# A change to a kernel

A Trainium2 kernel in raw Bass. Each change is traced through the code before it is run; then its result is given, and at the end why.

## The inputs

From the reference program:

~~~python
kernel_name = 'mk_seq_postln_d1_jaxref_r8_83fcb6'
~~~

The reference program's inputs, by name, type and shape:

~~~text
L0_attn_X: float32 [1, 2048, 256]
L0_attn_Wq: float32 [256, 256]
L0_attn_bq: float32 [256]
L0_attn_Wk: float32 [256, 256]
L0_attn_bk: float32 [256]
L0_attn_Wv: float32 [256, 256]
L0_attn_bv: float32 [256]
L0_attn_Wo: float32 [256, 256]
L0_attn_bo: float32 [256]
L0_ffn_w_gate: int8 [256, 1024]
L0_ffn_w_up: int8 [256, 1024]
L0_ffn_w_down: int8 [1024, 256]
L0_ffn_s_gate: float32 [1024]
L0_ffn_s_up: float32 [1024]
L0_ffn_s_down: float32 [256]
~~~

## The kernel

This version passes the check below. Parts that the changes do not touch are left out, as marked.

~~~python
import math
import numpy as np
import concourse.bass as bass
from concourse import mybir
from contextlib import ExitStack
def layer_program(nc, X, Wq, bq, Wk, bk, Wv, bv, Wo, bo, w_gate, w_up, w_down, s_gate, s_up, s_down, out):
    f32, f32r, bf16 = mybir.dt.float32, mybir.dt.float32r, mybir.dt.bfloat16
    i8, i32 = mybir.dt.int8, mybir.dt.int32
    ALU = mybir.AluOpType
    ACT = mybir.ActivationFunctionType
    AXX = mybir.AxisListType.X
    MAX_ACROSS = bass.bass_isa.ReduceOp.max
    P = 128
    S, HID = X.shape[1], X.shape[2]
    NH = 16
    HD = HID // NH
    INTER = s_gate.shape[0]
    KO = HID // P
    TT = S // P
    CW = 512
    CH = S // CW
    TPC = TT // CH
    MT = INTER // P
    HPB = P // HD
    NQ = 4
    QUADS = NH // NQ
    STEPS = CH * QUADS
    UPS = TT
    UW = CW // HD
    SHIFT_ROWS = 2
    PROD = 1 + SHIFT_ROWS
    ROWS = PROD + 3 * HD
    HALF = 64
    VW = HD + 1
    NSLOT = 2
    HALVES = 6
    RESULTS = 3
    SCALE = float(HD) ** -0.5
    SAFE = 40.0
    EPS = 1e-5
    POLY = dict(a=-1.7910860616458801, b=29.463461117307876, c=366.63643517373805, e=3.375058155969141,
                scale=0.0009381183410730146, d=-0.9116985966799364)
    TO_BITS = SCALE * math.log2(math.e) * 2 ** 23
    LOWEST = -126.0 * 2 ** 23
    FRACTION, ONE, EXPONENT, BIAS = 0x007FFFFF, 0x3F800000, 0x7F800000, 0x40000000
    with ExitStack() as ctx:
        KB = 1024
        arena_at = (nc.sbuf_base + 63) // 64 * 64
        place_at = [arena_at]
        def place(name, shape, dt, at=None):
            size = int(np.prod(shape[1:])) * {f32: 4, f32r: 4, i32: 4, bf16: 2, i8: 1}[dt]
            where = place_at[0] if at is None else at
            if at is None:
                place_at[0] += (size + 63) // 64 * 64
            return nc.alloc_sbuf_tensor_at(name, shape, dt, offset=where)
        def region(size):
            at = place_at[0]
            place_at[0] += size
            return at
        x_tok = place("x_tok", [P, TT, HID], f32)
        at = region((4 + 2 * RESULTS) * KB)
# ... lines 62 to 66 left out
        wo = place("wo", [P, KO, HID], f32)
# ... lines 68 to 92 left out
        at = place_at[0]
# ... lines 94 to 104 left out
        at = region(32 * KB)
        qy = place("qy", [P, CH, KO, 2, CW], f32r, at)
        at = region(48 * KB)
# ... lines 108 to 110 left out
        w_hi = place("w_hi", [P, 2, KO, HID], f32r, at + 32 * KB)
        w_lo = place("w_lo", [P, 2, KO, HID], f32r, at + 36 * KB)
        wg = place("wg", [P, KO, INTER], f32r, at)
        wu = place("wu", [P, KO, INTER], f32r, at + 8 * KB)
        h_hi = place("h_hi", [P, MT, CW], f32r, at + 16 * KB)
        h_lo = place("h_lo", [P, MT, CW], f32r, at + 32 * KB)
        at = region(8 * KB)
        q_slot = [place(f"q_slot{i}", [P, 2, CW], f32r, at + 4 * KB * i) for i in range(NSLOT)]
        h32 = place("h32", [P, 2, CW], f32, at)
        sg = place("sg", [P, 2, CW], f32, at + 4 * KB)
        at = region(33 * KB)
        probs = place("probs", [P, HALVES + 1, 2, CW], f32, at)
        at32 = place("at32", [P, KO, VW, UW], f32, at + 24 * KB)
        attn_q = [place(f"attn_q{i}", [P, HD, UW], f32, at + 29 * KB + 2 * KB * i) for i in range(2)]
        q_tile = place("q_tile", [P, 2, P], f32r, at + 24 * KB)
        row_max = place("row_max", [P, STEPS, NQ * TPC], f32, at + 25 * KB)
        shift_rest = place("shift_rest", [HALF, CW], f32, at + 26 * KB)
        xt_hi = place("xt_hi", [P, KO, S], f32r, at)
        xt_lo = place("xt_lo", [P, KO, S], f32r, at + 16 * KB)
        at_dram = nc.dram_tensor("at_dram", [CH, HD, NH, VW, UW], f32).ap()
        ps = ctx.enter_context(nc.psum_tensor("ps", [P, 8, CW], f32))
        ACC = 6
        def sem(name):
            return ctx.enter_context(nc.semaphore(name))
        x_loaded = [sem(f"x_loaded{c}") for c in range(CH)]
# ... lines 136 to 179 left out
        poly_bits = sem("poly_bits")
        poly_exponent = sem("poly_exponent")
        poly_square = sem("poly_square")
        poly_line = sem("poly_line")
        poly_cube = sem("poly_cube")
        poly_done = sem("poly_done")
        pv_done = sem("pv_done")
        attn_saved = sem("attn_saved")
        at_put = [sem(f"at_put{i}") for i in range(2)]
        at_moved = sem("at_moved")
        den_ready = sem("den_ready")
        attn_scaled = sem("attn_scaled")
        ffn_w_ready = sem("ffn_w_ready")
        bo_added = sem("bo_added")
        wo_psum = sem("wo_psum")
        ln1_sum = sem("ln1_sum")
        ln1_stat = sem("ln1_stat")
        ln1_var = sem("ln1_var")
        ln1_rstd = sem("ln1_rstd")
        ln1_mean = sem("ln1_mean")
        ln1_ready = sem("ln1_ready")
        yt_psum = sem("yt_psum")
        yt_hi_ready = sem("yt_hi_ready")
        yt_ready = sem("yt_ready")
        gate_up_psum = sem("gate_up_psum")
        gate_up_free = sem("gate_up_free")
# ... lines 206 to 230 left out
        FFN_BANK = 7
        LAST = CH - 1
        EVEN = 2
        def out_bank(c, b):
            return FFN_BANK if c < LAST else 1 + 2 * b
        def turn_bank(c, ko):
            return FFN_BANK if c < LAST - 1 else 2 * ko
        def gate_bank(u):
            return u % 2 if u else 4
        def up_bank(u):
            return 2 + u % 2 if u else 5
        QK = [(c, k) for c in range(CH) for k in (0, 2, 1, 3)]
        NQK = len(QK)
        QK_BANKS = 4
        X_BANK = 6
        WARM_BANK, WARM_BEFORE, WARM_BEHIND = 5, 24, 8
        V_BANK = [4, 5, 2, 3, 4, 7, 6, 7]
        V_LATE = 6
        NORM_BANK = [6, 7, 0, 1]
        LAST_SQUARES = NQK - 4
        QUERY = 16 * 2 * NQ
        SHIFT = 16 * NQ
        def loaded(s):
            return QUERY + (s // 2) * (QUERY + SHIFT)
        def keys_of(quad):
            return 16 * 2 * NQ * 2 if quad == 0 else 16 * (2 * NQ + 2)
        def poly_tiles(s):
            return [2, 5, 8, 11, 14] if s <= QUADS else [2, 6, 10, 13]
        def value_order(s):
            behind = ({2: 4, 5: 7, 8: 10, 11: 13, 14: 15} if len(poly_tiles(s)) == 5 else {2: 5, 6: 9, 10: 12, 13: 15})
            late = {behind[kt]: kt for kt in poly_tiles(s)}
            others = [kt for kt in range(UPS) if kt not in poly_tiles(s)]
            return [late[i] if i in late else others.pop(0) for i in range(UPS)]
        def slot_of(g):
            return HALVES if g == HALVES // 2 else (0, 2, 4, 1, 3, 5)[g % HALVES]
        ORDER = [value_order(s) for s in range(STEPS)]
        BY_POLY = [2 * (UPS * s + kt) for s in range(STEPS) for kt in poly_tiles(s)]
        POLY_NO = {g: n for n, g in enumerate(BY_POLY)}
        def poly_products(g):
            s, kt = g // 2 // UPS, g // 2 % UPS
            return UPS * s + ORDER[s].index(kt) + 1
        def products_of(g):
            return g // 2 + 1
        def part_of(c, k, part):
            if k < 2:
                return qy[:, c, k, part, :]
            return k_part[k - 2][:, part, c * CW:(c + 1) * CW]
        @block.sync
        def _(sp):
            def load_weight(i, w):
                sp.dma_start(w_raw[:, i, :].rearrange("p (k n) -> p k n", k=KO),
                             w.rearrange("(k p) n -> p k n", p=P)).then_inc(w_loaded[i], 16)
            def load_x(j):
                for d in range(CH):
                    sp.dma_start(x_tok[UW * d:UW * (d + 1), TPC * j:TPC * (j + 1), :], x_view[j, d]
                                 ).then_inc(x_loaded[j], 16)
            for d in range(2):
                sp.dma_start(x_tok[UW * d:UW * (d + 1), 0:TPC, :], x_view[0, d]).then_inc(x_loaded[0], 16)
            load_weight(1, Wk)
            load_x(1)
# ... lines 291 to 294 left out
            sp.dma_start(bo_b[:], bo.partition_broadcast(P)).then_inc(bo_loaded, 16)
            sp.dma_start(wo[:], Wo.rearrange("(k p) n -> p k n", p=P)).then_inc(w_loaded[3], 16)
            sp.dma_start(sdown_b[:], s_down.partition_broadcast(P)).then_inc(scales_loaded, 16)
            sp.dma_start(sgate_c[:], s_gate.rearrange("(k p) -> p k", p=P),
# ... lines 299 to 301 left out
            def load_q(s, slot, hh, done):
                h, base, c = NQ * (s % QUADS) + hh, HALF * (hh % 2) + PROD, s // QUADS
                row, ko = HD * (h % HPB), h // HPB
                dst, src = q_slot[slot].bitcast(f32), qy.bitcast(f32)
                sp.dma_start(dst[base:base + 2 * HD, hh // 2, :],
                             src[row:row + HD, c, ko, 0:1, :].to_broadcast([HD, 2, CW])
                             ).then_inc(done, 16)
                sp.dma_start(dst[base + 2 * HD:base + 3 * HD, hh // 2, :],
                             src[row:row + HD, c, ko, 1, :]).then_inc(done, 16)
            def load_k(quad, hh, first=0, last=S):
                h, base = NQ * quad + hh, HALF * (hh % 2) + PROD
                row, ko = HD * (h % HPB), h // HPB
                dst, src = k_stack[quad].bitcast(f32), k_part[ko].bitcast(f32)
                sp.dma_start(dst[base:base + 2 * HD, hh // 2, first:last],
                             src[row:row + HD, 0:2, first:last]).then_inc(k_loaded[quad], 16)
                sp.dma_start(dst[base + 2 * HD:base + 3 * HD, hh // 2, first:last],
                             src[row:row + HD, 0, first:last]).then_inc(k_loaded[quad], 16)
            def load_keys(quad):
                ones = k_stack[0].bitcast(f32)
                for half in range(2):
                    at = HALF * half
                    sp.dma_start(k_stack[quad].bitcast(f32)[at:at + PROD, :, :], ones[at:at + PROD, :, :]
                                 ).then_inc(k_loaded[quad], 16)
                for hh in range(NQ):
                    load_k(quad, hh)
            def load_queries(s, slot, done):
                for hh in range(NQ):
                    load_q(s, slot, hh, done)
            def load_shift(s, slot, done):
                for hh in range(NQ):
                    at, row = HALF * (hh % 2) + 1, NQ * s + hh
                    sp.dma_start(q_slot[slot].bitcast(f32)[at:at + SHIFT_ROWS, hh // 2, :],
                                 shift.bitcast(f32)[row:row + 1, :, :]).then_inc(done, 16)
            def move_out(s):
                c = s // QUADS
                for hh in range(NQ):
                    sp.dma_start(at_dram[c, :, NQ * (s % QUADS) + hh, :, :].rearrange("r d u -> d r u"),
                                 attn_q[s % 2][32 * hh:32 * hh + VW, :, :]).then_inc(at_put[s % 2], 16)
            def move_in(c):
                for i in range(2):
                    sp.wait_ge(at_put[i], 16 * NQ * (QUADS // 2) * (c + 1))
                if c:
                    sp.wait_ge(wo_psum, 2 * c)
                for ko in range(KO):
                    sp.dma_start(at32[:, ko, :, :], at_dram[c, HPB * ko:HPB * (ko + 1), :, :, :]
                                 .rearrange("r h d u -> (r h) d u")).then_inc(at_moved, 16)
            def load_last_keys():
                for quad in range(2):
                    sp.wait_ge(k_loaded[quad], keys_of(quad))
                load_keys(3)
# ... lines 352 to 368 left out
            with sp.If(need_exact > 0):
                load_last_keys()
                sp.wait_ge(q_loaded[0], QUERY)
                for s in range(STEPS):
                    if s:
                        sp.wait_ge(gen_max, s * NQ * TPC + 2)
                    load_queries(s, 0, gen_loaded)
                sp.wait_ge(gen_max, STEPS * NQ * TPC + 2)
                load_queries(0, 0, gen_reloaded)
                sp.wait_ge(gen_split, 3)
# ... lines 379 to 381 left out
            for s in range(STEPS):
# ... lines 383 to 388 left out
                if s + NSLOT < STEPS:
                    sp.wait_ge(scores_ready, 2 * UPS * (s + 1))
                    load_queries(s + NSLOT, s % NSLOT, q_loaded[s % NSLOT])
                    load_shift(s + NSLOT, s % NSLOT, q_loaded[s % NSLOT])
# ... lines 393 to 399 left out
            for c in range(LAST):
                sp.wait_ge(ln2_ready, 2 * c + 2)
                for d in range(CH):
                    sp.dma_start(out_view[c, d], out_tmp[UW * d:UW * (d + 1), :, :]).then_inc(stored, 16)
            for i in range(TPC):
                if i < TPC - 1:
# ... lines 406 to 408 left out
                for d in range(CH if i == 0 else 2):
                    sp.dma_start(out_view[LAST, d, :, i, :], out_tmp[UW * d:UW * (d + 1), i, :]).then_inc(stored, 16)
            sp.wait_ge(stored, 16 * CH * (LAST + TPC))
        @block.gpsimd
        def _(pool):
            steps = [0]
            def then(instruction):
                steps[0] += 1
                instruction.then_inc(pool_step, 1)
                pool.wait_ge(pool_step, steps[0])
# ... lines 419 to 424 left out
            nc.gpsimd.affine_select(out=head_sum[:], in_=head_sum[:], compare_op=ALU.is_ge, fill=0.0, base=HD - 1,
                                    pattern=[[HD, 32]], channel_multiplier=-1).then_inc(consts_ready, 1)
            nc.gpsimd.memset(minus_half[:], -0.5).then_inc(warm_ready, 1)
            pool.wait_ge(warm_ready, 1)
            for half in range(2):
                nc.gpsimd.memset(k_stack[0].bitcast(f32)[HALF * half:HALF * half + PROD, :, :], 1.0
                                 ).then_inc(ones_ready, 1)
                pool.wait_ge(ones_ready, half + 1)
            pool.wait_ge(w_ready, 3)
            nc.gpsimd.memset(v_all[:, :, :, HD:VW], 1.0).then_inc(v_ones, 1)
# ... lines 435 to 442 left out
            def ln1_power(c):
                pool.wait_ge(ln1_var, c + 1)
                nc.gpsimd.tensor_tensor(rstd[:, TPC * c:TPC * (c + 1)], var_eps[:], minus_half[:], ALU.pow
                                        ).then_inc(ln1_rstd, 1)
# ... lines 447 to 463 left out
            def tail_add(i):
                pool.wait_ge(tail_scaled, i + 1)
                nc.gpsimd.tensor_tensor(r_tmp[:, i, :], r_tmp[:, i, :], x_by[:, i, LAST, :], ALU.add
                                        ).then_inc(tail_sum, 1)
            def tail_power(i):
                pool.wait_ge(tail_var, i + 1)
                nc.gpsimd.tensor_tensor(rstd[:, i:i + 1], var_eps[:, i:i + 1], minus_half[:, 0:1], ALU.pow
                                        ).then_inc(tail_rstd, 1)
# ... lines 472 to 477 left out
        def _(act):
# ... lines 479 to 488 left out
            def hi_of_w(i):
                act.wait_ge(w_loaded[i], 16)
                nc.scalar.copy(w_hi[:, i, :, :] if i < 2 else wv_hi[:], w_raw[:, i, :].rearrange("p (k n) -> p k n", k=KO)
                               ).then_inc(w_hi_ready, 1)
            def hi_of_x(c):
                for ko in range(KO):
                    t = KO * c + ko
                    act.wait_ge(xt_psum, t + 1)
                    nc.scalar.copy(xt_hi[:, ko, c * CW:(c + 1) * CW], ps[:, X_BANK + ko, :]
                                   ).then_inc(xt_hi_ready, 1)
# ... lines 499 to 517 left out
            for g in range(2 * UPS * STEPS):
# ... lines 519 to 522 left out
                if g >= HALVES and products_of(g - HALVES) > waited:
                    waited = products_of(g - HALVES)
                    act.wait_ge(pv_done, waited)
                nc.scalar.activation(
                    probs[:, slot_of(g), first:2, :].rearrange("p a b -> p (a b)"),
# ... lines 528 to 532 left out
            def h_high(u):
                act.wait_ge(gate_up_free, u + 1)
                nc.scalar.copy(h_hi[:, u % MT, :], h32[:, u % 2, :]).then_inc(h_hi_ready, 1)
            for u in range(CH * MT):
                act.wait_ge(gate_up_psum, u + 1)
                if u >= 2:
                    act.wait_ge(gate_up_free, u - 1)
                nc.scalar.activation(sg[:, u % 2, :], ps[:, gate_bank(u), :], ACT.Silu, scale=sgate_c[:, u % MT:u % MT + 1]
                                     ).then_inc(silu_done, 1)
# ... lines 542 to 546 left out
            def store_half(i):
                for d in range(2, CH):
                    act.dma_start(out_view[LAST, d, :, i, :], out_tmp[UW * d:UW * (d + 1), i, :]).then_inc(stored, 16)
            for i in range(TPC - 1):
                act.wait_ge(tail_mean, i + 1)
# ... lines 552 to 559 left out
        def _(dve):
            steps = [0]
            def then(instruction):
                steps[0] += 1
                instruction.then_inc(dve_step, 1)
                dve.wait_ge(dve_step, steps[0])
# ... lines 566 to 570 left out
            def lo_of_w(i):
                dve.wait_ge(w_hi_ready, i + 1)
                hi, lo = (w_hi[:, i, :, :], w_lo[:, i, :, :]) if i < 2 else (wv_hi[:], wv_lo[:])
                nc.vector.tensor_tensor(lo, w_raw[:, i, :].rearrange("p (k n) -> p k n", k=KO), hi.bitcast(f32),
                                        ALU.subtract).then_inc(w_ready, 1)
            def lo_of_x(c):
                for ko in range(KO):
                    dve.wait_ge(xt_hi_ready, KO * c + ko + 1)
                    nc.vector.tensor_tensor(xt_lo[:, ko, c * CW:(c + 1) * CW], ps[:, X_BANK + ko, :],
                                            xt_hi[:, ko, c * CW:(c + 1) * CW].bitcast(f32), ALU.subtract
                                            ).then_inc(xt_ready, 1)
# ... lines 582 to 599 left out
            def save_v(p):
                dve.wait_ge(v_psum, p + 1)
                nc.vector.tensor_tensor(
                    v_all[:, 2 * p:2 * p + 2, :, 0:HD],
                    ps[:, V_BANK[p], :].rearrange("p (t h d) -> p t h d", t=2, d=HD),
                    bv_b[:].rearrange("p (h d) -> p h d", d=HD).unsqueeze(1).to_broadcast([P, 2, NH, HD]),
                    ALU.add).then_inc(v_ready, 1)
# ... lines 607 to 614 left out
            def write_bound(slot):
                for half in range(2):
                    row = q_slot[slot][HALF * half:HALF * half + 1, :, :]
                    nc.vector.tensor_scalar(row, row.bitcast(f32), bound_neg[HALF * half:HALF * half + 1, 0:1], None,
                                            ALU.add).then_inc(bound_ready, 1)
# ... lines 620 to 627 left out
            with dve.If(need_exact > 0):
# ... lines 629 to 651 left out
                nc.vector.scalar_tensor_tensor(shift_rest[:], turned, -1.0, shift[:, 0, :].bitcast(f32), ALU.mult,
                                               ALU.subtract).then_inc(gen_split, 1)
                dve.wait_ge(gen_split, 2)
                nc.vector.tensor_copy(shift[:, 1, :], shift_rest[:]).then_inc(gen_split, 1)
            for p in range(V_LATE, TT // 2):
                save_v(p)
            def save_attn(s):
                dve.wait_ge(pv_done, UPS * (s + 1))
                if s >= 2:
                    dve.wait_ge(at_put[s % 2], 16 * NQ * (s // 2))
                nc.vector.tensor_copy(attn_q[s % 2][:], ps[:, ACC, :].rearrange("p (u r) -> p r u", r=HD)
                                      ).then_inc(attn_saved, 1)
            def scale_attn(c):
                dve.wait_ge(at_moved, 16 * KO * (c + 1))
                nc.vector.reciprocal(den[:], at32[:, :, HD, :]).then_inc(den_ready, 1)
                dve.wait_ge(den_ready, c + 1)
                nc.vector.tensor_tensor(at32[:, :, 0:HD, :], at32[:, :, 0:HD, :],
                                        den[:].unsqueeze(2).to_broadcast([P, KO, HD, UW]), ALU.mult
                                        ).then_inc(attn_scaled, 1)
            def add_bias(c):
                if c == 0:
                    dve.wait_ge(bo_loaded, 16)
                nc.vector.tensor_tensor(x_by[:, :, c, :], x_by[:, :, c, :],
                                        bo_b[:].unsqueeze(1).to_broadcast([P, TPC, HID]), ALU.add
                                        ).then_inc(bo_added, 1)
            def ln1_add(c, b):
                bank = out_bank(c, b)
                dve.wait_ge(wo_psum, 2 * c + b + 1)
                dve.wait_ge(bo_added, c + 1 if c < LAST else CH)
                nc.vector.tensor_tensor(x_by[:, 2 * b:2 * b + 2, c, :], x_by[:, 2 * b:2 * b + 2, c, :],
                                        ps[:, bank, :].rearrange("p (a b) -> p a b", a=2), ALU.add
                                        ).then_inc(ln1_sum, 1)
            def ln1_stats(c):
                for j in range(TPC):
                    dve.wait_ge(ln1_sum, 2 * c + j // 2 + 1)
                    last = nc.vector.bn_stats(stats[:, TPC * c + j, :], x_by[:, j, c, :])
                last.then_inc(ln1_stat, 1)
            def ln1_variance(c):
                dve.wait_ge(ln1_stat, c + 1)
                for t in range(TPC * c, TPC * (c + 1)):
                    last = nc.vector.bn_aggr(mean_var[:, t, :], stats[:, t, :])
                then(last)
                if c:
                    dve.wait_ge(ln1_rstd, c)
                nc.vector.tensor_scalar(var_eps[:], mean_var[:, TPC * c:TPC * (c + 1), 1], EPS, None, ALU.add
                                        ).then_inc(ln1_var, 1)
            def ln1_scale(c):
                dve.wait_ge(ln1_rstd, c + 1)
                for j in range(TPC):
                    t = TPC * c + j
                    nc.vector.tensor_scalar(x_by[:, j, c, :], x_by[:, j, c, :], mean_var[:, t, 0:1], rstd[:, t:t + 1],
                                            ALU.subtract, ALU.mult).then_inc(ln1_ready, 1)
            def ln1_parts(c, ko):
                bank = turn_bank(c, ko)
                dve.wait_ge(yt_psum, KO * c + ko + 1)
                nc.vector.tensor_copy(qy[:, c, ko, 0, :], ps[:, bank, :]).then_inc(yt_hi_ready, 1)
                dve.wait_ge(yt_hi_ready, KO * c + ko + 1)
                nc.vector.tensor_tensor(qy[:, c, ko, 1, :], ps[:, bank, :], qy[:, c, ko, 0, :].bitcast(f32), ALU.subtract
                                        ).then_inc(yt_ready, 1)
            def exponentials(n):
                g = BY_POLY[n]
                ring, res = g % 3, poly[:, n % RESULTS, :]
                mant_f, bits_f = mant.bitcast(f32), bits.bitcast(f32)
                if n:
                    dve.wait_ge(poly_done, n)
                dve.wait_ge(scores_ready, g + 1)
                nc.vector.tensor_scalar(bits[:], ps[:, 2 * ring, :], TO_BITS, LOWEST, ALU.mult, ALU.max
                                        ).then_inc(poly_read, 1)
                dve.wait_ge(poly_read, n + 1)
                nc.vector.tensor_scalar(mant[:], bits[:], FRACTION, ONE, ALU.bitwise_and, ALU.bitwise_or
                                        ).then_inc(poly_bits, 1)
                dve.wait_ge(poly_bits, n + 1)
                nc.vector.tensor_scalar(bits[:], bits[:], EXPONENT, BIAS, ALU.bitwise_and, ALU.bitwise_xor
                                        ).then_inc(poly_exponent, 1)
                if n >= RESULTS:
                    dve.wait_ge(pv_done, poly_products(BY_POLY[n - RESULTS]))
                nc.vector.scalar_tensor_tensor(res, mant_f[:], POLY["a"], mant_f[:], ALU.add, ALU.mult
                                               ).then_inc(poly_square, 1)
                dve.wait_ge(poly_square, 2 * n + 1)
                nc.vector.tensor_scalar(mant_f[:], mant_f[:], POLY["e"], POLY["scale"], ALU.add, ALU.mult
                                        ).then_inc(poly_line, 1)
                nc.vector.scalar_tensor_tensor(res, res, POLY["b"], res, ALU.add, ALU.mult
                                               ).then_inc(poly_square, 1)
                dve.wait_ge(poly_square, 2 * n + 2)
                dve.wait_ge(poly_line, n + 1)
                nc.vector.scalar_tensor_tensor(res, res, POLY["c"], mant_f[:], ALU.add, ALU.mult
                                               ).then_inc(poly_cube, 1)
                dve.wait_ge(poly_exponent, n + 1)
                dve.wait_ge(poly_cube, n + 1)
                nc.vector.scalar_tensor_tensor(res, res, POLY["d"], bits_f[:], ALU.add, ALU.mult
                                               ).then_inc(poly_done, 1)
            for s in range(STEPS):
                c = s // QUADS - 1
                if s:
                    save_attn(s - 1)
                tiles = [POLY_NO[2 * (UPS * s + kt)] for kt in poly_tiles(s)]
                stage = s % QUADS
                if s < 2:
                    for n in tiles:
                        exponentials(n)
                    continue
                exponentials(tiles[0])
                if c >= 0 and stage == 1:
                    scale_attn(c)
                if c >= 0 and stage == 2:
                    ln1_add(c, 0)
                if c >= 0 and stage == 3:
                    ln1_add(c, 1)
                if c >= 1 and stage == 0:
                    ln1_parts(c - 1, 0)
                exponentials(tiles[1])
                if c >= 0 and stage == 1:
                    add_bias(c)
                if s == STEPS - 2:
                    add_bias(LAST)
                if c >= 0 and stage == 3:
                    ln1_stats(c)
                if c >= 1 and stage == 0:
                    ln1_parts(c - 1, 1)
                exponentials(tiles[2])
                if c >= 0 and stage == 3:
                    ln1_variance(c)
                for n in tiles[3:]:
                    exponentials(n)
                if c >= 0 and stage == 3:
                    ln1_scale(c)
            save_attn(STEPS - 1)
            dve.wait_ge(scales_loaded, 16 * 3)
            def scale_down(c):
                for b in range(2):
                    dve.wait_ge(down_psum, c * TPC + 2 * b + 2)
                    nc.vector.tensor_tensor(r_tmp[:, 2 * b:2 * b + 2, :], ps[:, 4 + 2 * b:6 + 2 * b, 0:HID],
                                            sdown_b[:].unsqueeze(1).to_broadcast([P, 2, HID]), ALU.mult
                                            ).then_inc(down_free, 1)
            def ln2_stats(c, b):
                dve.wait_ge(ln2_sum, c + 1)
                for i in range(2 * b, 2 * b + 2):
                    last = nc.vector.bn_stats(stats[:, i, :], r_tmp[:, i, :])
                last.then_inc(ln2_stat, 1)
            def ln2_variance(c):
                dve.wait_ge(ln2_stat, 2 * c + 2)
                for i in range(TPC):
                    last = nc.vector.bn_aggr(mean_var[:, i, :], stats[:, i, :])
                last.then_inc(ln2_aggr, 1)
                dve.wait_ge(ln2_aggr, c + 1)
                nc.vector.tensor_scalar(var_eps[:], mean_var[:, 0:TPC, 1], EPS, None, ALU.add).then_inc(ln2_var, 1)
            def ln2_scale(c, b):
                dve.wait_ge(ln2_rstd, c + 1)
                if c and b == 0:
                    dve.wait_ge(stored, 16 * CH * c)
                for i in range(2 * b, 2 * b + 2):
                    last = nc.vector.tensor_scalar(out_tmp[:, i, :], r_tmp[:, i, :], mean_var[:, i, 0:1],
                                                   rstd[:, i:i + 1], ALU.subtract, ALU.mult)
                last.then_inc(ln2_ready, 1)
            def h_low(u):
                dve.wait_ge(h_hi_ready, u + 1)
                nc.vector.tensor_tensor(h_lo[:, u % MT, :], h32[:, u % 2, :], h_hi[:, u % MT, :].bitcast(f32),
                                        ALU.subtract).then_inc(h_ready, 1)
            for c in range(CH):
                for m in range(MT):
# ... lines 812 to 820 left out
                    nc.vector.scalar_tensor_tensor(h32[:, u % 2, :], ps[:, up_bank(u), :], sup_c[:, m:m + 1],
                                                   sg[:, u % 2, :], ALU.mult, ALU.mult).then_inc(gate_up_free, 1)
                    if m:
                        h_low(u - 1)
                    if m == MT - 1:
                        h_low(u)
                    if c and m in (2, 3):
                        ln2_stats(c - 1, m - 2)
                    if c and m == 4:
                        ln2_variance(c - 1)
                    if c and m in (5, 6):
                        ln2_scale(c - 1, m - 5)
                if c == 0:
                    ln1_parts(LAST - 1, 0)
                    ln1_parts(LAST - 1, 1)
                    scale_attn(LAST)
                if c == 1:
                    ln1_stats(LAST)
                    ln1_variance(LAST)
                    ln1_scale(LAST)
                if c == 2:
                    ln1_parts(LAST, 0)
                    ln1_parts(LAST, 1)
            def tail_scale(i):
                dve.wait_ge(down_psum, LAST * TPC + i + 1)
                nc.vector.tensor_tensor(r_tmp[:, i, :], ps[:, 4 + i, 0:HID], sdown_b[:], ALU.mult
                                        ).then_inc(tail_scaled, 1)
            def tail_stats(i):
                dve.wait_ge(tail_sum, i + 1)
                nc.vector.bn_stats(stats[:, i, :], r_tmp[:, i, :]).then_inc(tail_stat, 1)
                dve.wait_ge(tail_stat, i + 1)
                nc.vector.bn_aggr(mean_var[:, i, :], stats[:, i, :]).then_inc(tail_aggr, 1)
                dve.wait_ge(tail_aggr, i + 1)
                nc.vector.tensor_scalar(var_eps[:, i:i + 1], mean_var[:, i, 1:2], EPS, None, ALU.add
                                        ).then_inc(tail_var, 1)
            def tail_mean_of(i):
                dve.wait_ge(tail_rstd, i + 1)
                nc.vector.scalar_tensor_tensor(neg_mean[:, i:i + 1], mean_var[:, i, 0:1], -1.0, rstd[:, i:i + 1],
                                               ALU.mult, ALU.mult).then_inc(tail_mean, 1)
# ... lines 860 to 873 left out
            nc.vector.tensor_scalar(out_tmp[:, i, :], r_tmp[:, i, :], mean_var[:, i, 0:1], rstd[:, i:i + 1],
                                    ALU.subtract, ALU.mult).then_inc(tail_ready, 1)
        @block.tensor
        def _(pe):
            def keep_busy(count):
                for _ in range(count):
                    nc.tensor.transpose(ps[:, WARM_BANK, 0:P], ident[:], ident[:])
# ... lines 881 to 883 left out
            def turn_x(j):
                pe.wait_ge(x_loaded[j], 16 * CH)
                if j:
                    pe.wait_ge(xt_ready, KO * j)
                for ko in range(KO):
                    turned = ps[:, X_BANK + ko, :].rearrange("p (d c u) -> p c d u", c=CH, u=UW)
                    for c in range(CH):
                        last = nc.tensor.transpose(turned[:, c, :, :], x_by[:, j, c, ko * P:(ko + 1) * P], ident[:])
                    last.then_inc(xt_psum, 1)
            turn_x(0)
            keep_busy(WARM_BEHIND)
            def products(dst, hi_w, lo_w, hi_x, lo_x, first=False):
                terms = [(w, x, ko) for w, x in ((hi_w, hi_x), (hi_w, lo_x), (lo_w, hi_x)) for ko in range(KO)]
                for n, (w, x, ko) in enumerate(terms):
                    if first and n == KO:
                        pe.wait_ge(xt_ready, KO)
                        pe.wait_ge(w_ready, 1)
                    last = nc.tensor.matmul(dst, w(ko), x(ko), start=(n == 0), stop=(n == len(terms) - 1))
                return last
# ... lines 903 to 918 left out
            def norms(n):
                k = QK[NQK - 4 + n][1]
                pe.wait_ge(squares_act, n + 1)
                pe.wait_ge(squares_pool, LAST_SQUARES - 3 + n)
                if n >= 2:
                    pe.wait_ge(lo_ready, NQK - 5 + n)
                for c in range(CH):
                    last = nc.tensor.matmul(ps[32 * c:32 * c + 32, NORM_BANK[n], :], head_sum[:],
                                            squares[:, k, c * CW:(c + 1) * CW], start=True, stop=True)
                if n % 2:
                    last.then_inc(norms_psum, 1)
# ... lines 930 to 955 left out
            with pe.If(need_exact > 0):
# ... lines 957 to 963 left out
                with pe.Fori(0, CH) as c:
                    for quad in range(QUADS):
                        with pe.Fori(0, TPC) as t:
                            pe.wait_ge(gen_tile, ((c * QUADS + quad) * TPC + t) * 2 + 2)
                            for hh in range(NQ):
                                base, p = HALF * (hh % 2), hh // 2
                                pe.wait_ge(gen_max, ((c * QUADS + quad) * TPC + t) * NQ + hh + 1)
                                for b in range(CH):
                                    last = nc.tensor.matmul(ps[:, 4 * (hh % 2) + b, :],
# ... lines 973 to 975 left out
                                last.then_inc(gen_scores, 1)
                pe.wait_ge(gen_max, STEPS * NQ * TPC + 2)
                for t in range(TPC):
                    nc.tensor.transpose(ps[0:HALF, 0, t * P:(t + 1) * P],
# ... lines 980 to 983 left out
            def scores(g):
                u, p = g // 2, g % 2
                s, kt, ring = u // UPS, u % UPS, g % 3
                slot = s % NSLOT
                if kt == 0 and p == 0:
                    pe.wait_ge(q_loaded[slot], loaded(s))
                    if s < QUADS:
                        pe.wait_ge(k_loaded[s], keys_of(s))
                    if s == 0:
                        pe.wait_ge(ones_ready, 2)
                    if s < NSLOT:
                        pe.wait_ge(bound_ready, 2 * (s + 1))
                if g == 0:
                    pe.wait_ge(norms_ready, 2)
                elif g < 3:
                    pe.wait_ge(v_ready, 3 + g)
                else:
                    pe.wait_ge(exp_done, g - 2)
                    if g - 3 in POLY_NO:
                        pe.wait_ge(poly_read, POLY_NO[g - 3] + 1)
                for half in range(2):
                    base = HALF * half
                    last = nc.tensor.matmul(ps[:, 2 * ring + half, :],
                                            k_stack[s % QUADS][base:base + ROWS, p, kt * P:(kt + 1) * P],
                                            q_slot[slot][base:base + ROWS, p, :], start=True, stop=True)
                last.then_inc(scores_ready, 1)
            def prob_times_v(u):
                s, kt = u // UPS, u % UPS
                if u == 0:
                    pe.wait_ge(v_ones, 1)
                    pe.wait_ge(v_ready, V_LATE + 1)
                elif u == 2 * (V_LATE + 1):
                    pe.wait_ge(v_ready, TT // 2)
                elif kt == 0:
                    pe.wait_ge(attn_saved, s)
                tiles = [ORDER[s][kt], kt, kt, kt]
                pairs = [2 * (UPS * s + tiles[hh]) + hh // 2 for hh in range(NQ)]
                pe.wait_ge(exp_done, 1 + max(pairs[i] for i in range(NQ) if i or pairs[0] not in POLY_NO))
                if pairs[0] in POLY_NO:
                    pe.wait_ge(poly_done, POLY_NO[pairs[0]] + 1)
                for hh in range(NQ):
                    g = pairs[hh]
                    if hh == 0 and g in POLY_NO:
                        prob = poly[:, POLY_NO[g] % RESULTS, :]
                    else:
                        prob = probs[:, slot_of(g), hh % 2, :]
                    last = nc.tensor.matmul(ps[32 * hh:32 * hh + VW, ACC, :],
                                            v_all[:, tiles[hh], NQ * (s % QUADS) + hh, :],
                                            prob, start=(kt == 0), stop=(kt == TT - 1))
                last.then_inc(pv_done, 1)
            def project_out(c, j):
                if j == 0:
                    pe.wait_ge(attn_scaled, c + 1)
                if c == 0 and j == 0:
                    pe.wait_ge(w_loaded[3], 16)
                if j == 0 and c == LAST:
                    pe.wait_ge(gate_up_free, MT)
                elif j == 0 and c:
                    pe.wait_ge(yt_ready, KO * c)
                if j == 2 and c < LAST:
                    pe.wait_ge(ln1_sum, 2 * c + 1)
                half = j % 2
                dst = ps[:, out_bank(c, j // 2), half * HID:(half + 1) * HID]
                for ko in range(KO):
                    if c < LAST:
                        for d in range(CH):
                            last = nc.tensor.matmul(dst[UW * d:UW * (d + 1), :], at32[:, ko, CH * j + d, :],
                                                    wo[:, ko, :], start=(ko == 0), stop=(ko == KO - 1))
                    else:
                        last = nc.tensor.matmul(dst, at32[:, ko, CH * j:CH * (j + 1), :].rearrange("p d u -> p (d u)"),
                                                wo[:, ko, :], start=(ko == 0), stop=(ko == KO - 1))
                if half:
                    last.then_inc(wo_psum, 1)
            def turn_y(c, ko):
                bank = turn_bank(c, ko)
                if ko == 0 and c >= LAST - 1:
                    pe.wait_ge(gate_up_free, MT - 1 if c < LAST else 3 * MT - 1)
                if ko == 0:
                    pe.wait_ge(ln1_ready, TPC * (c + 1))
                elif c < LAST - 1:
                    pe.wait_ge(yt_ready, KO * c + 1)
                for j in range(TPC):
                    last = nc.tensor.transpose(ps[:, bank, j * P:(j + 1) * P], x_by[:, j, c, ko * P:(ko + 1) * P],
                                               ident[:])
                last.then_inc(yt_psum, 1)
            UNITS = UPS * STEPS
            for u in range(UNITS):
                scores(2 * u)
                scores(2 * u + 1)
                if u < 2:
                    project_v(V_LATE + u)
                if u >= 2:
                    prob_times_v(u - 2)
                s, kt = u // UPS, u % UPS
                c, stage = s // QUADS - 1, s % QUADS
                if c >= 0 and stage in (1, 2) and kt in (8, 15):
                    project_out(c, 2 * (stage - 1) + kt // 15)
                if c >= 1 and stage == 0 and kt in (3, 8):
                    turn_y(c - 1, kt // 8)
            def gate_up(u):
                c, m = u // MT, u % MT
                for w, bank in ((wg, gate_bank(u)), (wu, up_bank(u))):
                    for ko in range(KO):
                        for part in range(2):
                            last = nc.tensor.matmul(ps[:, bank, :], w[:, ko, m * P:(m + 1) * P], qy[:, c, ko, part, :],
                                                    start=(ko == 0 and part == 0), stop=(ko == KO - 1 and part == 1))
                last.then_inc(gate_up_psum, 1)
            pe.wait_ge(ffn_w_ready, 2)
            pe.wait_ge(yt_ready, KO)
# ... lines 1093 to 1096 left out
            def down(u):
                c, m = u // MT, u % MT
                pe.wait_ge(h_ready, u + 1)
                if u == 0:
                    pe.wait_ge(ffn_w_ready, 3)
                    pe.wait_ge(attn_saved, STEPS)
                if m == 0 and c:
                    pe.wait_ge(down_free, 2 * c)
                for i in range(TPC):
                    last = down_tile(m, i)
                    if m == MT - 1:
                        last.then_inc(down_psum, 1)
            def down_tile(m, i):
                for j, h in enumerate((h_hi, h_lo)):
                    last = nc.tensor.matmul(ps[:, 4 + i, 0:HID], h[:, m, i * P:(i + 1) * P], wd[:, m, :],
                                            start=(m == 0 and j == 0), stop=(m == MT - 1 and j == 1))
                return last
            for u in range(CH * MT):
                c, m = u // MT, u % MT
                if u == MT:
                    for j in range(TPC):
                        project_out(LAST, j)
                if u == MT + 1:
                    pe.wait_ge(ln1_sum, 2 * CH)
                if m == 0 and c:
                    pe.wait_ge(yt_ready, KO * (CH if c == LAST else LAST))
                if m == 0 and c < LAST:
                    pe.wait_ge(yt_ready, KO * (c + 1))
                if u >= 2:
                    pe.wait_ge(gate_up_free, u - 1)
                if u:
                    gate_up(u)
                if m == MT - 1 and c in (0, LAST - 1):
                    turn_y(LAST if c else LAST - 1, 0)
# ... lines 1131 to 1145 left out
_INS = ['L0_attn_X', 'L0_attn_Wq', 'L0_attn_bq', 'L0_attn_Wk', 'L0_attn_bk', 'L0_attn_Wv', 'L0_attn_bv', 'L0_attn_Wo',
        'L0_attn_bo', 'L0_ffn_w_gate', 'L0_ffn_w_up', 'L0_ffn_w_down', 'L0_ffn_s_gate', 'L0_ffn_s_up', 'L0_ffn_s_down']
def kernel(**inputs):
# ... lines 1149 to 1152 left out
    for name in _INS:
# ... lines 1154 to 1157 left out
        args.append(nc.dram_tensor(f"in_{name}", a.shape, mybir.dt.from_np(a.dtype), kind="ExternalInput").ap())
    shape = np.shape(inputs['L0_attn_X'])
    args.append(nc.dram_tensor("out_0", shape, mybir.dt.float32, kind="ExternalOutput").ap())
# ... lines 1161 to 1164 left out
~~~

## The check

Each version is built for the chip and then run in the instruction-level simulator with its race detector on. The run must end, and the outputs must be finite and agree with the reference within bounds. A version can fail by a data race, a semaphore race, a deadlock, NaN or inf, wrong values, a read of memory that it has not written, or a refusal by the build. The simulator fills memory that was never written with NaN and refuses most reads of bytes that still belong to an earlier tile.

## Change 1, to the kernel above

~~~diff
--- before.py
+++ after.py
@@ -120,6 +120,10 @@
         sg = place("sg", [P, 2, CW], f32, at + 4 * KB)
         at = region(33 * KB)
         probs = place("probs", [P, HALVES + 1, 2, CW], f32, at)
+        at_hi = place("at_hi", [P, KO, HD, UW], f32r, at)
+        at_lo = place("at_lo", [P, KO, HD, UW], f32r, at + 4 * KB)
+        wo_hi = place("wo_hi", [P, KO, HID], f32r, at + 8 * KB)
+        wo_lo = place("wo_lo", [P, KO, HID], f32r, at + 10 * KB)
         at32 = place("at32", [P, KO, VW, UW], f32, at + 24 * KB)
         attn_q = [place(f"attn_q{i}", [P, HD, UW], f32, at + 29 * KB + 2 * KB * i) for i in range(2)]
         q_tile = place("q_tile", [P, 2, P], f32r, at + 24 * KB)
@@ -189,6 +193,8 @@
         at_moved = sem("at_moved")
         den_ready = sem("den_ready")
         attn_scaled = sem("attn_scaled")
+        out_hi_ready = sem("out_hi_ready")
+        out_ready = sem("out_ready")
         ffn_w_ready = sem("ffn_w_ready")
         bo_added = sem("bo_added")
         wo_psum = sem("wo_psum")
@@ -255,7 +261,7 @@
         def keys_of(quad):
             return 16 * 2 * NQ * 2 if quad == 0 else 16 * (2 * NQ + 2)
         def poly_tiles(s):
-            return [2, 5, 8, 11, 14] if s <= QUADS else [2, 6, 10, 13]
+            return [2, 5, 8, 11, 14] if s <= QUADS or s % QUADS == QUADS - 1 and s < STEPS - 1 else [2, 6, 10, 13]
         def value_order(s):
             behind = ({2: 4, 5: 7, 8: 10, 11: 13, 14: 15} if len(poly_tiles(s)) == 5 else {2: 5, 6: 9, 10: 12, 13: 15})
             late = {behind[kt]: kt for kt in poly_tiles(s)}
@@ -668,6 +674,16 @@
                 nc.vector.tensor_tensor(at32[:, :, 0:HD, :], at32[:, :, 0:HD, :],
                                         den[:].unsqueeze(2).to_broadcast([P, KO, HD, UW]), ALU.mult
                                         ).then_inc(attn_scaled, 1)
+            def split_out():
+                dve.wait_ge(pv_done, UPS * STEPS)
+                nc.vector.tensor_copy(wo_hi[:], wo[:]).then_inc(out_hi_ready, 1)
+                dve.wait_ge(attn_scaled, CH)
+                nc.vector.tensor_copy(at_hi[:], at32[:, :, 0:HD, :]).then_inc(out_hi_ready, 1)
+                dve.wait_ge(out_hi_ready, 1)
+                nc.vector.tensor_tensor(wo_lo[:], wo[:], wo_hi[:].bitcast(f32), ALU.subtract).then_inc(out_ready, 1)
+                dve.wait_ge(out_hi_ready, 2)
+                nc.vector.tensor_tensor(at_lo[:], at32[:, :, 0:HD, :], at_hi[:].bitcast(f32), ALU.subtract
+                                        ).then_inc(out_ready, 1)
             def add_bias(c):
                 if c == 0:
                     dve.wait_ge(bo_loaded, 16)
@@ -751,12 +767,8 @@
                         exponentials(n)
                     continue
                 exponentials(tiles[0])
-                if c >= 0 and stage == 1:
+                if c == 0 and stage == 1:
                     scale_attn(c)
-                if c >= 0 and stage == 2:
-                    ln1_add(c, 0)
-                if c >= 0 and stage == 3:
-                    ln1_add(c, 1)
                 if c >= 1 and stage == 0:
                     ln1_parts(c - 1, 0)
                 exponentials(tiles[1])
@@ -765,16 +777,22 @@
                 if s == STEPS - 2:
                     add_bias(LAST)
                 if c >= 0 and stage == 3:
-                    ln1_stats(c)
+                    ln1_scale(c)
                 if c >= 1 and stage == 0:
                     ln1_parts(c - 1, 1)
                 exponentials(tiles[2])
-                if c >= 0 and stage == 3:
+                if c >= 0 and stage == 2:
+                    ln1_add(c, 1)
+                exponentials(tiles[3])
+                if c >= 0 and stage == 2:
+                    ln1_stats(c)
                     ln1_variance(c)
-                for n in tiles[3:]:
+                if c >= 1 and stage == 0:
+                    scale_attn(c)
+                if c >= 0 and stage == 1:
+                    ln1_add(c, 0)
+                for n in tiles[4:]:
                     exponentials(n)
-                if c >= 0 and stage == 3:
-                    ln1_scale(c)
             save_attn(STEPS - 1)
             dve.wait_ge(scales_loaded, 16 * 3)
             def scale_down(c):
@@ -834,6 +852,7 @@
                     ln1_parts(LAST - 1, 0)
                     ln1_parts(LAST - 1, 1)
                     scale_attn(LAST)
+                    split_out()
                 if c == 1:
                     ln1_stats(LAST)
                     ln1_variance(LAST)
@@ -1036,24 +1055,30 @@
                     pe.wait_ge(attn_scaled, c + 1)
                 if c == 0 and j == 0:
                     pe.wait_ge(w_loaded[3], 16)
-                if j == 0 and c == LAST:
-                    pe.wait_ge(gate_up_free, MT)
-                elif j == 0 and c:
+                elif j == 0:
                     pe.wait_ge(yt_ready, KO * c)
-                if j == 2 and c < LAST:
+                if j == 2:
                     pe.wait_ge(ln1_sum, 2 * c + 1)
                 half = j % 2
                 dst = ps[:, out_bank(c, j // 2), half * HID:(half + 1) * HID]
                 for ko in range(KO):
-                    if c < LAST:
-                        for d in range(CH):
-                            last = nc.tensor.matmul(dst[UW * d:UW * (d + 1), :], at32[:, ko, CH * j + d, :],
-                                                    wo[:, ko, :], start=(ko == 0), stop=(ko == KO - 1))
-                    else:
-                        last = nc.tensor.matmul(dst, at32[:, ko, CH * j:CH * (j + 1), :].rearrange("p d u -> p (d u)"),
-                                                wo[:, ko, :], start=(ko == 0), stop=(ko == KO - 1))
+                    for d in range(CH):
+                        last = nc.tensor.matmul(dst[UW * d:UW * (d + 1), :], at32[:, ko, CH * j + d, :], wo[:, ko, :],
+                                                start=(ko == 0), stop=(ko == KO - 1))
                 if half:
                     last.then_inc(wo_psum, 1)
+            def project_last():
+                pe.wait_ge(out_ready, 2)
+                pe.wait_ge(gate_up_free, MT)
+                terms = [(x, w, ko) for x, w in ((at_hi, wo_hi), (at_lo, wo_hi), (at_hi, wo_lo)) for ko in range(KO)]
+                for j in range(TPC):
+                    half = j % 2
+                    for n, (x, w, ko) in enumerate(terms):
+                        last = nc.tensor.matmul(ps[:, out_bank(LAST, j // 2), half * HID:(half + 1) * HID],
+                                                x[:, ko, CH * j:CH * (j + 1), :].rearrange("p d u -> p (d u)"),
+                                                w[:, ko, :], start=(n == 0), stop=(n == len(terms) - 1))
+                    if half:
+                        last.then_inc(wo_psum, 1)
             def turn_y(c, ko):
                 bank = turn_bank(c, ko)
                 if ko == 0 and c >= LAST - 1:
@@ -1066,6 +1091,7 @@
                     last = nc.tensor.transpose(ps[:, bank, j * P:(j + 1) * P], x_by[:, j, c, ko * P:(ko + 1) * P],
                                                ident[:])
                 last.then_inc(yt_psum, 1)
+            OUT_AT = [(1, 8), (1, 12), (2, 1), (2, 8)], [(1, 3), (1, 10), (2, 1), (2, 8)]
             UNITS = UPS * STEPS
             for u in range(UNITS):
                 scores(2 * u)
@@ -1076,8 +1102,8 @@
                     prob_times_v(u - 2)
                 s, kt = u // UPS, u % UPS
                 c, stage = s // QUADS - 1, s % QUADS
-                if c >= 0 and stage in (1, 2) and kt in (8, 15):
-                    project_out(c, 2 * (stage - 1) + kt // 15)
+                if c >= 0 and (stage, kt) in OUT_AT[c > 0]:
+                    project_out(c, OUT_AT[c > 0].index((stage, kt)))
                 if c >= 1 and stage == 0 and kt in (3, 8):
                     turn_y(c - 1, kt // 8)
             def gate_up(u):
@@ -1114,8 +1140,7 @@
             for u in range(CH * MT):
                 c, m = u // MT, u % MT
                 if u == MT:
-                    for j in range(TPC):
-                        project_out(LAST, j)
+                    project_last()
                 if u == MT + 1:
                     pe.wait_ge(ln1_sum, 2 * CH)
                 if m == 0 and c:
~~~

### Trace

1. Hunks in order.
- New f32r views `at_hi`, `at_lo`, `wo_hi`, `wo_lo` at offsets 0, 4, 8 and 10 KB of the `probs` region.
- New semaphores `out_hi_ready`, `out_ready`.
- `poly_tiles` gives five tiles for more steps.
- New DVE `split_out`.
- In the DVE step loop, `scale_attn`, `ln1_add`, `ln1_stats`, `ln1_variance` and `ln1_scale` move.
- `split_out()` follows `scale_attn(LAST)`.
- `project_out` loses its LAST branch, and PE `project_last` replaces it.
- `OUT_AT` sets new unit positions, and the call sites change with it.

2. Sizes. Two halves of HID fill 512 columns, so HID=256, KO=2, HD=16. `V_BANK` has 8 entries, so TT=16, S=2048, CH=4, TPC=4, UPS=16, STEPS=16, UW=32, VW=17, LAST=3. `wg` takes 8 KB, so INTER=1024 and MT=8.

3. Do the new views fit? `at_hi` is 2·16·32·4 = 4096 bytes (0 to 4 KB) and `at_lo` is 4 to 8 KB. `wo_hi` is 2·256·4 = 2048 bytes (8 to 10 KB) and `wo_lo` is 10 to 12 KB. `at32` starts at 24 KB and takes 4352 bytes; `attn_q` starts at 29 KB. The views overlap only `probs` slots 0 to 2 and the early `xt_hi`. No region grows.

4. Can `split_out` overwrite live `probs`? It begins with `dve.wait_ge(pv_done, UPS * STEPS)`, 256. The last product, u=255, waits for `exp_done` 1+511=512, so every exponential is written and every product has read. That wait covers both the write-after-read and the write-after-write.

5. Who orders DVE's read of `wo` after its DMA? DVE has no wait on `w_loaded[3]`. PE waits for it in `project_out(0, 0)` at s=5, and `pv_done` 256 comes from later PE matmuls. The order is transitive through PE, and real.

6. Reads after writes inside `split_out`. `at_hi` reads `at32` after `attn_scaled` 4. `wo_lo` waits for `out_hi_ready` 1 and `at_lo` for 2. Both increments are DVE's, with `wo_hi` first; the Trainium skill's PSUM page describes that queue as strict FIFO, so value 1 means `wo_hi`. The waits matter, because the DRAIN alone does not protect a same-engine read, and they are present. Shapes agree: [128,2,16,32] against `at32[:, :, 0:HD, :]`, and [128,2,256] for `wo`.

7. `project_last` operands. Stationary is `x[:, ko, 4j:4j+4, :]`, 128 columns of f32r; moving is 256 columns of f32r. Both were produced rounded by DVE, and output is fp32 in banks 1 and 3. Six terms run per half: hi·hi, lo·hi, hi·lo, over two ko. Half 1's start clears the bits of a bank whose half 0 group is already closed, so data stays. The product keeps near-fp32 accuracy. `wo_psum` still rises by 2, to 8.

8. Removed waits for the last chunk. `attn_scaled` 4 is implied by `out_ready` 2. `gate_up_free` 8 is kept: it comes after DVE's read of `sg` and bank 3 for u=7, so ACT's read of bank 1 is finished too. The old LAST path had no `ln1_sum` wait, because its banks differ. `ln1_add(LAST, ...)` lies in left-out lines; the `ln1_sum` 8 wait at u=9 still guards banks 1 and 3, while `gate_up(8)` uses 0 and 2.

9. Can PE and DVE block each other there? DVE reaches `split_out` after c=0's eight units, `ln1_parts(2, ...)` and `scale_attn(3)`. Those need `turn_y(2, ...)`, issued from u=7, partly in left-out lines that do not change. All other inputs rest on work that PE issues before u=8. PE at u=8 therefore gets `out_ready` 2.

10. Chunk 0, s=5, tiles [2,6,10,13]. DVE does tile 2, `scale_attn(0)`, tile 6, `add_bias(0)`, tiles 10 and 13, `ln1_add(0, 0)`. PE projects j=0 at kt 8 after `attn_scaled` 1, and j=1 at kt 12, giving `wo_psum` 1. DVE's tile 10 needs scores past kt 8, and the DVE work that PE needs before them, the earlier scale included, stands ahead of tile 10. At s=6, kt 1 (u=97), PE issues `prob_times_v(95)` and then waits for `ln1_sum` 1. DVE produces it before `save_attn(5)`, which itself needs that product: no cycle.

11. s=6. PE projects j=2 at kt 1 and j=3 at kt 8, `wo_psum` 2. DVE does tiles 2, 6, 10, then `ln1_add(0, 1)`, tile 13, stats and variance. `bo_added` 1 is present. Stats wait for `ln1_sum` 1 and 2. `ln1_scale(0)` at s=7 waits for `ln1_rstd` 1 from Pool, and `mean_var` is fenced by `then(last)`.

12. Chunks 1 and 2. At s=8, tiles[4:] is empty, so `scale_attn(1)` follows all four exponentials. Does `move_in(1)` arrive? Its place in the sync loop is left out. It needs `attn_saved` 8, made at the start of s=8, and `wo_psum` 2. Even behind `scores_ready` for all of step 8 it would run, since every polynomial of that step is already complete. PE then projects at (9,3), waiting for `attn_scaled` 2 and `yt_ready` 2, and at (9,10). `ln1_add(1, 0)` ends s=9. s=12 to 14 repeat this; `add_bias(LAST)` makes `bo_added` 4, above the 3 needed.

13. Bank 7 reuse. `project_out(c, 0)` waits for `yt_ready` 2c, `project_out(c, 2)` for `ln1_sum` 2c+1, `turn_y(c, 0)` for `ln1_ready` 4(c+1). In bank 7 `turn_y(c, 1)` waits for `yt_ready` 2c+1, and each of these waits follows DVE's last read of the bank. At s=8, `turn_y(0, 0)` at kt 3 and `(0, 1)` at kt 8 match DVE's `ln1_parts` after tiles 2 and 6. No collision appears.

14. Five tiles at s=7 and s=11. `value_order(7)` is 0,1,3,4,2,6,7,5,9,10,8,12,13,11,15,14, a permutation; `POLY_NO` and `poly_products` follow. Position 2 reads tile 3 and is issued at kt 4, after its scores. Results rotate over three slots: tile 11 waits for tile 2's product at position 4, and tile 14 for tile 5's at position 7. At s=8 tile 2 waits for tile 8's product of s=7, tile 6 for tile 11's, tile 10 for tile 14's at position 15. None depends on later DVE work. At s=15, `s < STEPS - 1` keeps four tiles.

15. Call indexing. `OUT_AT[c > 0]` selects one of two lists, and its index gives j=0 to 3 in program order. c is at most 2 there, so the missing LAST branch is never needed. `elif j == 0` is reached for c≥1 only.

16. Weighing. No step ends in a fault. The riskiest new accesses are the writes of `at_hi` and `wo_hi` over `probs`, closed by `dve.wait_ge(pv_done, UPS * STEPS)`. The remaining doubt is the unseen place of `move_in` and of Pool's `ln1_power` against the earlier `scale_attn` and `ln1_scale`. The forecast is that it passes.

Verdict before the run: it passes the check (chance of passing: 86 in 100).

### Result

The version passed the check. It also gave the right result on a Trainium2 chip.

## Why change 1 passed

A near version deadlocked:

~~~text
DeadlockException: Deadlock detected!
simulate(): machine quiescent with 51 timeline(s) still parked — deadlock:
  core 0 I-1376: parked on SemWait { wait: SyncWait { sync_type: semaphore, id: 152, ant_name: Some("scores_ready"), wait_mode: sem_ge_imm, wait_value: Some(197), wait_reg: None }, receive_overhead_ns: 4 }
  core 0 I-3191: parked on SemWait { wait: SyncWait { sync_type: semaphore, id: 152, ant_name: Some("scores_ready"), wait_mode: sem_ge_imm, wait_value: Some(197), wait_reg: None }, receive_overhead_ns: 7 }
[cut]
~~~

From that version to this one:

~~~diff
--- before.py
+++ after.py
@@ -770,6 +770,4 @@
                 if c == 0 and stage == 1:
                     scale_attn(c)
-                if c >= 0 and stage == 2:
-                    ln1_add(c, 0)
                 if c >= 1 and stage == 0:
                     ln1_parts(c - 1, 0)
@@ -792,4 +790,6 @@
                 if c >= 1 and stage == 0:
                     scale_attn(c)
+                if c >= 0 and stage == 1:
+                    ln1_add(c, 0)
                 for n in tiles[4:]:
                     exponentials(n)
@@ -1092,5 +1092,5 @@
                                                ident[:])
                 last.then_inc(yt_psum, 1)
-            OUT_AT = [(1, 8), (1, 15), (2, 1), (2, 8)], [(1, 3), (1, 11), (2, 1), (2, 8)]
+            OUT_AT = [(1, 8), (1, 12), (2, 1), (2, 8)], [(1, 3), (1, 10), (2, 1), (2, 8)]
             UNITS = UPS * STEPS
             for u in range(UNITS):
~~~

The easiest place to break is chunk 0's `project_out(0, 2)`, which `OUT_AT` puts at stage 2, kt 1. That is unit 97, s=6, after `scores(195)`. There PE runs `pe.wait_ge(ln1_sum, 2 * c + 1)`, value 1, and PE issues `scores(196)` only in unit 98.

In the near version `ln1_add(0, 0)` stood in s=6 behind `exponentials(tiles[0])`. That tile is kt 2, so g = 2·(96+2) = 196 and DVE waits for `scores_ready` 197, the value in the message. PE needs DVE's `ln1_sum`, while DVE needs PE's score 196: a cycle. The message names the semaphore and value; that the parked DVE wait is this one is likely, since the instruction ids are not mapped to lines.

This version puts `if c >= 0 and stage == 1: ln1_add(c, 0)` behind `exponentials(tiles[3])` of s=5. It needs `wo_psum` 1, which PE gives at stage 1, kt 12, without further DVE work beyond that tile. So `ln1_sum` 1 arrives before DVE turns to s=6. Chunks 1 and 2 follow the same order at s=9 and s=13. The deciding rule comes from the code: each engine's stream is in order, so a signal must not stand behind a wait that its receiver has yet to satisfy.

The trace in hindsight. Step 10 decided it: it follows unit 97 to `ln1_sum` 1 and finds "DVE produces it before `save_attn(5)`", in s=5, where the near version produced it one tile too late. 

Step 12 rested on the left-out place of `move_in(1)`, and step 16 named that and Pool's `ln1_power`. The pass settles that neither blocks this version. The left-out code around `ln1_add(LAST, ...)` in step 8 also caused no failure here.

To carry over. When a PE task moves to an earlier unit in a software pipeline, find the DVE signal it waits for and check that no DVE wait in front of that signal needs scores which PE issues only after the task.
